# A change to a kernel

A Trainium2 kernel in Tile for eight cores. Each change is traced through the code before it is run; then its result is given, and at the end why.

## The inputs

From the reference program:

~~~python
kernel_name = 'mk_seq_postln_d1_jaxref_r8_bb4353'
~~~

The reference program's inputs, by name, type and shape, before any split over the cores:

~~~text
L0_attn_x: bfloat16 [2, 1024, 256]
L0_attn_Wq: bfloat16 [256, 2048]
L0_attn_Wk: bfloat16 [256, 512]
L0_attn_Wv: bfloat16 [256, 512]
L0_attn_Wo: bfloat16 [2048, 256]
L0_attn_head_scale: bfloat16 [1, 16, 1, 1]
L0_ffn_gamma: bfloat16 [256]
L0_ffn_beta: bfloat16 [256]
L0_ffn_mu: bfloat16 [256, 16, 128]
L0_ffn_scale: bfloat16 [1]
L0_ffn_W1: bfloat16 [16, 256, 64]
L0_ffn_b1: bfloat16 [16, 64]
L0_ffn_W2: bfloat16 [16, 64, 256]
L0_ffn_b2: bfloat16 [16, 256]
~~~

## The kernel

This version passes the check below.

~~~python
import contextlib
import math
import ml_dtypes
import numpy as np
from concourse import bass, mybir
from concourse.kernels.custom_comms.operand import DstId, remote_transfer
from concourse.libnrt import (
    TRN2_NUM_CORES_PER_NODE,
    PhysicalAddress,
    get_dma_mask_from_physical,
    logical_to_physical_core_id,
)
BF = mybir.dt.bfloat16
F32 = mybir.dt.float32
I32 = mybir.dt.int32
AF = mybir.ActivationFunctionType
ALU = mybir.AluOpType
AX = mybir.AxisListType
NODE = TRN2_NUM_CORES_PER_NODE
ARMS = 4 * NODE
LN_EPS = 1e-5
L2_EPS = 1e-12
GROUPS = [list(range(8))]
HEADS = ("core_b", "hbm")
def input_shard_spec():
    return {
        "L0_attn_x": ("core_a", None, None),
        "L0_attn_Wq": (None, HEADS),
        "L0_attn_Wk": (None, HEADS),
        "L0_attn_Wv": (None, HEADS),
        "L0_attn_Wo": (HEADS, None),
        "L0_attn_head_scale": (None, HEADS, None, None),
        "L0_ffn_mu": (None, HEADS, None),
        "L0_ffn_W1": (HEADS, None, None),
        "L0_ffn_b1": (HEADS, None),
        "L0_ffn_W2": (HEADS, None, None),
        "L0_ffn_b2": (HEADS, None),
    }
def _phys(node_parity):
    return [logical_to_physical_core_id(l, node_parity, trn_type="TRN2") for l in range(NODE)]
def _engines(src, dst, taken, count):
    free = get_dma_mask_from_physical(src, dst) & ~taken
    mine = [e for e in range(16) if free >> e & 1][:count]
    assert len(mine) == count
    return sum(1 << e for e in mine)
def group_send(tc, cc, sem, src_of, dst_of, own=None, local=None):
    for arm in tc.SwitchCoreId([mybir.EngineType.Pool], n=ARMS):
        phys = _phys(arm.node_id_4 & 1)
        lg = arm.logical % NODE
        me, taken, transfers = lg % 4, 0, []
        for r in range(4):
            if r == me:
                continue
            pd = phys[lg - me + r]
            mask = _engines(phys[lg], pd, taken, 4)
            taken |= mask
            pa = PhysicalAddress.from_phys(pd)
            transfers.append(
                remote_transfer(
                    dst_ids=[DstId(rid=pa.rid, pnc=pa.pnc)],
                    dma_engine_mask=mask,
                    remote_sem=sem.sem,
                    src=src_of(r),
                    dst=dst_of((me - r) % 4),
                )
            )
        cc.remote_dma_fused(transfers, local_sem=local)
        if own is not None:
            own(me)
GOT = 12
SAFE_SCORE = 60.0
SAFE_LOGIT = 40.0
def root_send(tc, cc, sem, src, dst_of, acquire, local=None):
    for arm in tc.SwitchCoreId([mybir.EngineType.Pool], n=ARMS):
        phys = _phys(arm.node_id_4 & 1)
        lg = arm.logical % NODE
        me = lg % 8
        pd = phys[lg - me]
        pa = PhysicalAddress.from_phys(pd)
        cc.remote_dma_fused(
            [
                remote_transfer(
                    dst_ids=[DstId(rid=pa.rid, pnc=pa.pnc)],
                    dma_engine_mask=_engines(phys[lg], pd, 0, 8),
                    remote_sem=sem.sem,
                    src=src,
                    dst=dst_of(me),
                )
            ],
            local_sem=local,
        )
        if me == 0:
            cc.wait_inc(sem, 64, acquire=[acquire])
def kernel(tc, ins, outs):
    nc = tc.nc
    N, D, DH, H = 1024, 256, 128, 4
    SCALE = 1.0 / math.sqrt(DH)
    x = ins["L0_attn_x"][:, :, :].flatten_outer_dims()
    out = outs[0][:, :, :].flatten_outer_dims()
    half = DH // 2
    inv_freq = 1.0 / 10000.0 ** (np.arange(0, DH, 2, dtype=np.float64) / DH)
    ang = np.arange(N, dtype=np.float64)[None, :] * inv_freq[:, None]
    ang = np.concatenate([ang[:, :512], ang[:, 512:]], axis=0)
    cs_np = np.stack([np.cos(ang), np.sin(ang)], axis=1)
    cs_d = nc.inline_tensor(cs_np.astype(ml_dtypes.bfloat16), name="rope_cs")
    with contextlib.ExitStack() as es:
        es.enter_context(
            tc.manual_schedule(
                engines={
                    mybir.EngineType.PE,
                    mybir.EngineType.Activation,
                    mybir.EngineType.DVE,
                    mybir.EngineType.Pool,
                    mybir.EngineType.SP,
                }
            )
        )
        cst = es.enter_context(tc.sbuf_pool(name="cst", bufs=1))
        wk = es.enter_context(tc.sbuf_pool(name="wk", bufs=2))
        big = es.enter_context(tc.psum_pool(name="big", bufs=2))
        sm = es.enter_context(tc.psum_pool(name="sm", bufs=4))
        V, A, G, PE = nc.vector, nc.scalar, nc.gpsimd, nc.tensor
        def mm(o, l, r, start=True, stop=True):
            PE.matmul(o, l, r, start=start, stop=stop)
        rsv = [cst.tile([128, 3, D], BF, name=f"rsv{c}") for c in range(2)]
        rso0 = [cst.tile([128, D], BF, name=f"own{c}") for c in range(2)]
        rxl = [cst.tile([128, 3, 257], F32, name=f"rxl{c}") for c in range(2)]
        rmu = cst.tile([128, 3, 2, 512], BF, name="rmu")
        rso = [cst.tile([128, 3, 2, D], BF, name=f"rso{q}") for q in range(2)]
        fin = cst.tile([128, 8, 2, D // 2], F32, name="fin")
        xs = cst.tile([128, 8, D], BF, name="xs")
        wq = cst.tile([128, 2, 512], BF, name="wq")
        wkk = cst.tile([128, 2, DH], BF, name="wkk")
        wv = cst.tile([128, 2, DH], BF, name="wv")
        csk = cst.tile([128, 2, 512], BF, name="csk")
        mus = cst.tile([128, 2, 512], BF, name="mus")
        xo = cst.tile([128, 2, D], BF, name="xo")
        wo = cst.tile([128, H, D], BF, name="wo")
        hs = cst.tile([128, H], BF, name="hs")
        gam = cst.tile([128, D], BF, name="gam")
        bet = cst.tile([128, D], BF, name="bet")
        scl = cst.tile([128, 1], BF, name="scl")
        w1 = cst.tile([128, 2, 4, 64], BF, name="w1")
        w2 = cst.tile([128, 2, D], BF, name="w2")
        b1 = cst.tile([128, 2], BF, name="b1")
        b2 = cst.tile([1, 4, D], BF, name="b2")
        xv = x.rearrange("(t p) d -> p t d", p=128)
        ld = nc.sync.dma_start
        ld(out=xs[:, 0:4, :], in_=xv[:, 0:4, :])
        A.dma_start(out=wkk[:], in_=ins["L0_attn_Wk"][:, :].rearrange("(k p) m -> p k m", p=128))
        ld(out=xs[:, 4:8, :], in_=xv[:, 4:8, :])
        A.dma_start(out=csk[:], in_=cs_d[:, :, :])
        A.dma_start(out=wq[:], in_=ins["L0_attn_Wq"][:, :].rearrange("(k p) m -> p k m", p=128))
        ld(out=wv[:], in_=ins["L0_attn_Wv"][:, :].rearrange("(k p) m -> p k m", p=128))
        ld(out=mus[:], in_=ins["L0_ffn_mu"][:, :, :].rearrange("(k p) e s -> p k (e s)", p=128))
        ld(out=scl[:], in_=ins["L0_ffn_scale"][:].partition_broadcast(128))
        ld(out=hs[:], in_=ins["L0_attn_head_scale"][:, :, :, :].rearrange("a h b c -> (a b c h)").partition_broadcast(128))
        ld(out=wo[:], in_=ins["L0_attn_Wo"][:, :].rearrange("(h p) m -> p h m", p=128))
        rank4 = nc.sync.partition_id() % 4
        for c in range(2):
            ld(out=xo[:, c, :], in_=x[bass.ds(rank4 * 128 + c * 512, 128), :])
        ld(out=gam[:], in_=ins["L0_ffn_gamma"][:].partition_broadcast(128))
        ld(out=bet[:], in_=ins["L0_ffn_beta"][:].partition_broadcast(128))
        for k in range(2):
            ld(out=w1[:, k], in_=ins["L0_ffn_W1"][:, k * 128 : (k + 1) * 128, :].rearrange("e p h -> p e h"))
        for q in range(2):
            ld(out=w2[:, q, :], in_=ins["L0_ffn_W2"][2 * q : 2 * q + 2, :, :].rearrange("e h d -> (e h) d"))
            ld(out=b1[:, q : q + 1], in_=ins["L0_ffn_b1"][2 * q : 2 * q + 2, :].rearrange("e h -> (e h)").unsqueeze(1))
        ld(out=b2[:], in_=ins["L0_ffn_b2"][:, :].unsqueeze(0))
        ones = cst.tile([128, 256], BF, name="ones")
        V.memset(ones[:], 1.0)
        idt = cst.tile([128, 128], BF, name="idt")
        G.affine_select(idt[:], ones[:, 0:128], pattern=[[1, 128]], base=0, channel_multiplier=-1, compare_op=ALU.is_equal, fill=0.0)
        onesf = cst.tile([128, 128], F32, name="onesf")
        V.memset(onesf[:], 1.0)
        idf = cst.tile([128, 128], F32, name="idf")
        G.affine_select(idf[:], onesf[:], pattern=[[1, 128]], base=0, channel_multiplier=-1, compare_op=ALU.is_equal, fill=0.0)
        mh = cst.tile([128, 8], F32, name="mh")
        V.memset(mh[:], -0.5)
        lnc = cst.tile([128, 2, 2], F32, name="lnc")
        V.memset(lnc[:, 0, 0:1], 1.0 + LN_EPS)
        V.memset(lnc[:, 0, 1:2], 1.0)
        V.memset(lnc[:, 1, 0:1], LN_EPS * LN_EPS)
        V.memset(lnc[:, 1, 1:2], LN_EPS)
        v = cst.tile([128, 8, 129], BF, name="v")
        V.memset(v[:, :, 128:129], 1.0)
        G.memset(fin[:], 0.0)
        oslow = cst.tile([128, H, N // 2], F32, name="oslow")
        G.memset(oslow[:], 0.0)
        oslow = oslow[:].rearrange("p h n -> p (h n)").bitcast(BF).rearrange("p (h n) -> p h n", h=H)
        blk2 = cst.tile([128, 2], BF, name="blk2")
        V.memset(blk2[:], 0.0)
        V.memset(blk2[0:64, 0:1], 1.0)
        V.memset(blk2[64:128, 1:2], 1.0)
        P = {(c, p): cst.tile([128, 4 * c + 4, 2, 512], BF, name=f"P{c}{p}") for c in range(2) for p in range(2)}
        slow_l = P[0, 0][:].rearrange("p j a i -> p (j a i)").bitcast(F32)
        slow_p = P[0, 1][:, 0:2].rearrange("p j a i -> p (j a i)")
        slow_t = P[0, 1][:, 2].rearrange("p a (n t) -> p (a n) t", t=128)
        slow_s = cst.tile([128, 4], F32, name="slow_s")
        finb = fin[:].rearrange("p r c d -> p (r c d)").bitcast(BF).rearrange("p (r c d) -> p r c d", r=8, c=2)
        cc = es.enter_context(
            tc.collective(
                replica_groups=GROUPS,
                shared_outs=[*[t[:] for t in rsv], *[t[:] for t in rxl], rmu[:], *[t[:] for t in rso], fin[:]],
                sems=12,
            )
        )
        S_RS, S_XL, S_MU, S_SO, S_FIN = (0, 1), (2, 3), 4, (5, 8), (6, 7)
        S_LOC = (9, 10, 11)
        def warm(ps, n):
            for _ in range(n):
                mm(ps[:, 0:256], ones[:, 0:128], ones[:])
        xT = cst.tile([128, 2, N], BF, name="xT")
        wp = sm.tile([128, 512], F32, name="wp", tag="m")
        warm(wp, 13)
        for q in range(4):
            pt = sm.tile([128, 2, 256], BF, name="pt", tag="m")
            for t in range(2):
                for k in range(2):
                    PE.transpose(pt[:, k, t * 128 : (t + 1) * 128], xs[:, 2 * q + t, k * 128 : (k + 1) * 128], idt[:])
            dst = xT[:, :, q * 256 : (q + 1) * 256]
            if q % 2:
                A.activation(dst, pt[:], AF.Copy)
            else:
                V.tensor_copy(dst, pt[:])
        csq = [cst.tile([128, 2, 512], BF, name=f"csq{c}") for c in range(2)]
        for hh in range(2):
            V.tensor_copy(csq[0][64 * hh : 64 * hh + 64], csk[0:64])
        wqd = cst.tile([128, 2, 2, 2, 2, 64], BF, name="wqd")
        for k in range(2):
            src = wq[:, k].rearrange("p (q a z d) -> p q a z d", q=2, a=2, z=2)
            for z in range(2):
                V.tensor_copy(wqd[:, k, 0, z], src[:, 0, :, z, :])
        for hh in range(2):
            G.tensor_copy(csq[1][64 * hh : 64 * hh + 64], csk[64:128])
        for k in range(2):
            src = wq[:, k].rearrange("p (q a z d) -> p q a z d", q=2, a=2, z=2)
            for z in range(2):
                G.tensor_copy(wqd[:, k, 1, z], src[:, 1, :, z, :])
        qrt = cst.tile([128, 2, 2, N], BF, name="qr")
        qr = [qrt[:, p] for p in range(2)]
        kc = cst.tile([128, 2, 512], BF, name="kc")
        kd = cst.tile([128, 2, 512], BF, name="kd")
        def q_proj(p, c, wide=False, defer=False):
            e = wk.tile([128, 2, 512], BF, name="e", bufs=4)
            if wide:
                ps = big.tile([128, 2, 512], F32, name="ps", tag="b")
                pss = [ps[:, z, :] for z in range(2)]
            else:
                pss = [sm.tile([128, 512], F32, name="pq", tag="m")[:] for z in range(2)]
            for z in range(2):
                for k in range(2):
                    mm(pss[z], wqd[:, k, p, z].rearrange("p a d -> p (a d)"), xT[:, k, c * 512 : c * 512 + 512], start=k == 0, stop=k == 1)
                if not wide and not (defer and z):
                    A.activation(e[:, z, :], pss[z], AF.Copy)
            if wide:
                A.activation(e[:], ps[:], AF.Copy)
            return (e, pss) if defer else e
        class Rope:
            def __init__(self, p, c, e):
                self.e, self.cs, self.dst = e, csq[c], qr[p][:, :, c * 512 : c * 512 + 512]
                self.t = wk.tile([128, 2, 512], BF, name="t")
                self.u = wk.tile([128, 2, 512], BF, name="u")
            def mul(self, pool=False):
                e, cs = self.e, self.cs
                V.tensor_tensor(out=self.t[:], in0=e[:], in1=cs[:, 0, :].unsqueeze(1).to_broadcast([128, 2, 512]), op=ALU.mult)
                if pool:
                    for z in (1, 0):
                        G.tensor_tensor(out=self.u[:, z], in0=e[:, z], in1=cs[:, 1, :], op=ALU.mult)
                else:
                    V.tensor_tensor(out=self.u[:], in0=e[:], in1=cs[:, 1, :].unsqueeze(1).to_broadcast([128, 2, 512]), op=ALU.mult)
                return self
            def add(self):
                V.tensor_tensor(out=self.dst[:, 0], in0=self.t[:, 0, :], in1=self.u[:, 1, :], op=ALU.subtract)
                V.tensor_tensor(out=self.dst[:, 1], in0=self.t[:, 1, :], in1=self.u[:, 0, :], op=ALU.add)
        def q_rope(p, c, e):
            Rope(p, c, e).mul().add()
        def v_proj(q):
            pv = sm.tile([128, 4, 128], F32, name="pv", tag="m")
            for t in range(4):
                for k in range(2):
                    j = 4 * q + t
                    mm(pv[:, t, :], xT[:, k, j * 128 : (j + 1) * 128], wv[:, k, :], start=k == 0, stop=k == 1)
            A.activation(v[:, 4 * q : 4 * q + 4, 0:128], pv[:], AF.Copy)
        psk = big.tile([128, 2, 512], F32, name="ps", tag="b")
        for z in range(2):
            for k in range(2):
                for c in range(2):
                    mm(psk[64 * c : 64 * c + 64, z, :], wkk[:, k, z * 64 : z * 64 + 64], xT[:, k, c * 512 : c * 512 + 512], start=k == 0, stop=k == 1)
        ke = wk.tile([128, 2, 512], BF, name="ke", bufs=1)
        kt = wk.tile([128, 2, 512], BF, name="t")
        ku = wk.tile([128, 2, 512], BF, name="u")
        for z in range(2):
            A.activation(ke[:, z], psk[:, z], AF.Copy)
            V.tensor_tensor(out=kt[:, z], in0=ke[:, z], in1=csk[:, 0, :], op=ALU.mult)
            V.tensor_tensor(out=ku[:, z], in0=ke[:, z], in1=csk[:, 1, :], op=ALU.mult)
        e00 = q_proj(0, 0, wide=True)
        e01 = q_proj(0, 1)
        v_proj(0)
        e11 = q_proj(1, 1)
        v_proj(1)
        e10, pss10 = q_proj(1, 0, defer=True)
        V.tensor_tensor(out=kc[:, 0], in0=kt[:, 0], in1=ku[:, 1], op=ALU.subtract)
        V.tensor_tensor(out=kc[:, 1], in0=kt[:, 1], in1=ku[:, 0], op=ALU.add)
        V.tensor_copy(kd[64:128], kc[0:64])
        Rope(0, 0, e00).mul(pool=True).add()
        sqs = {}
        def square(name, e, eng):
            sqs[name] = P[1, 1][:, len(sqs)]
            eng.tensor_tensor(out=sqs[name], in0=e[:], in1=e[:], op=ALU.mult)
        oT = cst.tile([128, H, N], BF, name="oT")
        prt = [cst.tile([128, 4, D], BF, name=f"prt{c}") for c in range(2)]
        def scores(c, p, j):
            off = max(0, j * 128 - c * 512)
            ps = big.tile([128, 2, 512], F32, name="ps", tag="b")
            jc, jj = j // 4, (j % 4) * 128
            for z in range(2):
                for a in range(2):
                    r = slice(64 * a, 64 * a + 64)
                    kt = kc if a == jc else kd
                    mm(ps[:, a, off:512], kt[r, z, jj : jj + 128], qr[p][r, z, c * 512 + off : c * 512 + 512], start=z == 0, stop=z == 1)
            A.activation(P[c, p][:, j, :, off:512], ps[:, :, off:512], AF.Exp, scale=SCALE)
            if j >= 4 * c:
                blk = P[c, p][:, j, :, off : off + 128]
                G.affine_select(blk, blk, pattern=[[0, 2], [1, 128]], base=0, channel_multiplier=-1, compare_op=ALU.is_ge, fill=0.0)
        class Av:
            def __init__(self, c, p, ib):
                self.c, self.p, self.ib = c, p, ib
                self.po = sm.tile([128, 2, 129], F32, name="po", tag="m")
            def half(self, a):
                c, ib = self.c, self.ib
                last = 4 * c + ib
                for j in range(last + 1):
                    mm(self.po[:, a, :], P[c, self.p][:, j, a, ib * 128 : (ib + 1) * 128], v[:, j, :], start=j == 0, stop=j == last)
                return self
            def norm(self, act=False):
                rz = wk.tile([128, 2], F32, name="rz")
                V.reciprocal(rz[:].unsqueeze(2), self.po[:, :, 128:129])
                on = wk.tile([128, 2, 128], BF, name="on", bufs=8)
                if act:
                    for a in range(2):
                        A.activation(on[:, a, :], self.po[:, a, 0:128], AF.Copy, scale=rz[:, a : a + 1])
                    return on
                V.tensor_tensor(out=on[:], in0=self.po[:, :, 0:128], in1=rz[:].unsqueeze(2).to_broadcast([128, 2, 128]), op=ALU.mult)
                return on
        def av_mm(c, p, ib):
            return Av(c, p, ib).half(0).half(1)
        def av(c, p, ib, act=False):
            return av_mm(c, p, ib).norm(act)
        def otr(c, p, i2, ons):
            pt = sm.tile([128, 2, 256], BF, name="pt", tag="m")
            for ii in range(2):
                for a in range(2):
                    PE.transpose(pt[:, a, ii * 128 : (ii + 1) * 128], ons[ii][:, a, :], idt[:])
            n0 = c * 512 + i2 * 256
            dst = oT[:, 2 * p : 2 * p + 2, n0 : n0 + 256]
            V.tensor_tensor(out=dst, in0=pt[:], in1=oslow[:, 2 * p : 2 * p + 2, n0 : n0 + 256], op=ALU.add)
        def wo_mm(c, i2):
            pw = sm.tile([128, 2, D], F32, name="pw", tag="m")
            order = [(ii, h) for hp in range(2) for ii in range(2) for h in (2 * hp, 2 * hp + 1)]
            for n, (ii, h) in enumerate(order):
                n0 = c * 512 + (2 * i2 + ii) * 128
                mm(pw[:, ii, :], oT[:, h, n0 : n0 + 128], wos[:, h, :], start=n == 0, stop=n == 7)
            return pw
        def send_rs(c):
            group_send(
                tc,
                cc,
                cc.sems[S_RS[c]],
                lambda r: prt[c][:, r, :],
                lambda k: rsv[c][:, k - 1, :],
                own=lambda me: G.tensor_copy(rso0[c][:], prt[c][:, me, :]),
                local=cc.sems[S_LOC[1]] if c == 0 else None,
            )
            cc.wait_inc(cc.sems[S_RS[c]], GOT, acquire=[rsv[c][:]])
        y = cst.tile([128, 2, D], F32, name="y")
        xnT = cst.tile([128, 2, 2, 128], BF, name="xnT")
        snd = [cst.tile([128, 257], F32, name=f"snd{c}") for c in range(2)]
        class Norm:
            def __init__(self, c):
                self.c = c
                self.sb = snd[c][:].bitcast(BF)
                self.xl = self.sb[:, 0:256]
                self.rn = snd[c][:, 256:257]
            def alloc(self):
                self.z = sm.tile([128, D], F32, name="z", tag="m")
            def stats(self):
                c, z = self.c, self.z
                mm(z[:], idt[:], xo[:, c, :], stop=False)
                mm(z[:], idt[:], rso0[c][:], start=False, stop=False)
                for r in range(3):
                    mm(z[:], idt[:], rsv[c][:, r, :], start=False, stop=r == 2)
                st = wk.tile([128, 6], F32, name="st")
                self.mv = mv = wk.tile([128, 2], F32, name="mv")
                V.bn_stats(st[:], z[:])
                V.bn_aggr(mv[:], st[:])
                vv = wk.tile([128, 2], F32, name="vv")
                self.rr = rr = wk.tile([128, 2], F32, name="rr")
                V.scalar_tensor_tensor(out=vv[:], in0=lnc[:, 0], scalar=mv[:, 1:2], in1=lnc[:, 1], op0=ALU.mult, op1=ALU.add)
                G.tensor_tensor(out=rr[:], in0=vv[:], in1=mh[:, 0:2], op=ALU.pow)
                self.tg = wk.tile([128, D], F32, name="tg")
                V.scalar_tensor_tensor(out=self.tg[:], in0=z[:], scalar=mv[:, 0:1], in1=gam[:], op0=ALU.subtract, op1=ALU.mult)
            def rows(self):
                V.scalar_tensor_tensor(out=self.xl, in0=self.tg[:], scalar=self.rr[:, 0:1], in1=bet[:], op0=ALU.mult, op1=ALU.add)
                sq = wk.tile([128, D], BF, name="sq")
                ss = wk.tile([128, 1], F32, name="ss")
                V.scalar_tensor_tensor(out=sq[:], in0=self.xl, scalar=1.0, in1=self.xl, op0=ALU.mult, op1=ALU.mult, accum_out=ss[:])
                V.tensor_scalar(out=ss[:], in0=ss[:], scalar1=L2_EPS * L2_EPS, scalar2=None, op0=ALU.max)
                G.tensor_tensor(out=self.rn, in0=ss[:], in1=mh[:, 0:1], op=ALU.pow)
            def flip(self):
                pt = sm.tile([128, 2, 128], BF, name="pt", tag="m")
                for k in range(2):
                    PE.transpose(pt[:, k, :], self.sb[:, k * 128 : (k + 1) * 128], idt[:])
                V.tensor_copy(self.sb[:, 256:512], pt[:].rearrange("p k n -> p (k n)"))
            def send(self):
                c = self.c
                group_send(tc, cc, cc.sems[S_XL[c]], lambda r: snd[c][:], lambda k: rxl[c][:, k - 1, :])
                cc.wait_inc(cc.sems[S_XL[c]], GOT, acquire=[rxl[c][:]])
            def rest(self):
                V.tensor_scalar(out=y[:, self.c, :], in0=self.z[:], scalar1=self.mv[:, 0:1], scalar2=self.rr[:, 1:2], op0=ALU.subtract, op1=ALU.mult)
                self.xn = wk.tile([128, D], BF, name="xn")
                V.tensor_scalar(out=self.xn[:], in0=self.xl, scalar1=self.rn, scalar2=None, op0=ALU.mult)
            def flip_xn(self):
                pt = sm.tile([128, 2, 128], BF, name="pt", tag="m")
                for k in range(2):
                    PE.transpose(pt[:, k, :], self.xn[:, k * 128 : (k + 1) * 128], idt[:])
                V.tensor_copy(xnT[:, :, self.c, :], pt[:])
        ET = cst.tile([128, 16, 2, 128], BF, name="ET")
        zn = cst.tile([128, 2], F32, name="zn")
        def combine_logits(c, s):
            pl = sm.tile([128, 4, 128], F32, name="pl", tag="m")
            for e in range(4):
                for k in range(2):
                    mm(pl[:, e, :], (rmu[:, s - 1] if s else mun[:])[:, k, e * 128 : (e + 1) * 128], xnT[:, k, c, :], start=k == 0, stop=k == 1)
            A.activation(ET[:, 4 * s : 4 * s + 4, c, :], pl[:], AF.Exp)
        def combine_norm(c):
            pz = sm.tile([128, 1], F32, name="pz", tag="m")
            for s in range(16):
                mm(pz[:], ET[:, s, c, :], ones[:, 0:1], start=s == 0, stop=s == 15)
            V.reciprocal(zn[:, c : c + 1], pz[:])
        mun = cst.tile([128, 2, 512], BF, name="mun")
        wos = cst.tile([128, H, D], BF, name="wos")
        msq = wk.tile([128, 2, 512], BF, name="msq", bufs=1)
        rs = wk.tile([128, 4], F32, name="rs")
        rsh = wk.tile([128, 2, 4], BF, name="rsh")
        r01 = Rope(0, 1, e01).mul(pool=True)
        V.tensor_copy(e10[:, 1, :], pss10[1])
        r01.add()
        for j in range(4):
            scores(0, 0, j)
        G.tensor_copy(kd[0:64], kc[64:128])
        square("e11", e11, G)
        square("k", ke, V)
        square("e00", e00, V)
        square("e01", e01, V)
        scores(1, 0, 0)
        scores(1, 0, 1)
        ons0 = [av(0, 0, 0), av(0, 0, 1)]
        q_rope(1, 1, e11)
        scores(1, 0, 2)
        ons0.append(av(0, 0, 2))
        square("e10", e10, V)
        scores(1, 0, 3)
        ons0.append(av(0, 0, 3))
        otr(0, 0, 0, ons0[0:2])
        pq = sm.tile([128, 5, 4, 2], F32, name="pq", tag="m")
        def row_sums(n, name):
            for b in range(4):
                for z in range(2):
                    mm(pq[:, n, b, :], sqs[name][:, z, b * 128 : (b + 1) * 128], blk2[:], start=z == 0, stop=z == 1)
        for n, name in enumerate(("k", "e00", "e01")):
            row_sums(n, name)
        scores(1, 0, 4)
        otr(0, 0, 1, ons0[2:4])
        row_sums(3, "e11")
        row_sums(4, "e10")
        mxs = cst.tile([128, 2], F32, name="mxs")
        pqf = pq[:].rearrange("p n b a -> p (n b a)")
        V.tensor_reduce(out=mxs[:, 0:1], in_=pqf[:, 0:8], axis=AX.X, op=ALU.max)
        V.tensor_reduce(out=mxs[:, 1:2], in_=pqf[:, 8:40], axis=AX.X, op=ALU.max)
        mxr = cst.tile([1, 2], F32, name="mxr")
        G.tensor_reduce(out=mxr[:], in_=mxs[:], axis=AX.C, op=ALU.max)
        bnd = cst.tile([1, 2], F32, name="bnd")
        V.tensor_tensor(out=bnd[:, 0:1], in0=mxr[:, 0:1], in1=mxr[:, 1:2], op=ALU.mult)
        V.tensor_tensor(out=bnd[:, 1:2], in0=scl[0:1], in1=scl[0:1], op=ALU.mult)
        safe = cst.tile([1, 2], I32, name="safe")
        V.tensor_scalar(out=safe[:, 0:1], in0=bnd[:, 0:1], scalar1=(SAFE_SCORE / SCALE) ** 2, scalar2=None, op0=ALU.is_le)
        V.tensor_scalar(out=safe[:, 1:2], in0=bnd[:, 1:2], scalar1=SAFE_LOGIT**2, scalar2=None, op0=ALU.is_le)
        V.tensor_tensor(out=msq[:], in0=mus[:], in1=mus[:], op=ALU.mult)
        scores(1, 0, 5)
        scores(1, 0, 6)
        ons = [av(1, 0, 0)]
        scores(1, 0, 7)
        scores(1, 1, 0)
        ons.append(av(1, 0, 1))
        pn = sm.tile([128, 4], F32, name="pn", tag="m")
        for s in range(4):
            for k in range(2):
                mm(pn[:, s : s + 1], msq[:, k, s * 128 : (s + 1) * 128], ones[:, 0:1], start=k == 0, stop=k == 1)
        nrm = wk.tile([128, 4], F32, name="nrm")
        V.tensor_scalar(out=nrm[:], in0=pn[:], scalar1=L2_EPS * L2_EPS, scalar2=None, op0=ALU.max)
        G.tensor_tensor(out=rs[:], in0=nrm[:], in1=mh[:, 0:4], op=ALU.pow)
        scores(1, 1, 1)
        scores(1, 1, 2)
        engines = [mybir.EngineType.PE, mybir.EngineType.Activation, mybir.EngineType.DVE, mybir.EngineType.Pool, mybir.EngineType.SP]
        def load_flag(n):
            return nc.values_load(safe[0:1, n : n + 1], engines=engines, min_val=0, max_val=1, skip_runtime_bounds_check_because="a comparison gives 0 or 1")
        safe_scores = load_flag(0)
        def shifted_exp(dst, src, z_out):
            nm = slow_s[:, 0:1]
            V.tensor_reduce(out=nm, in_=src, axis=AX.X, op=ALU.max)
            V.tensor_scalar(out=nm, in0=nm, scalar1=-1.0, scalar2=None, op0=ALU.mult)
            A.activation(dst, src, AF.Exp, bias=nm, accum_out=z_out)
        with tc.If(safe_scores < 1):
            q_rope(1, 0, e10)
            mask = P[1, 0][:, 0:2].rearrange("p j a i -> p (j a i)")[:, 0:1920]
            V.memset(mask, 0.0)
            G.affine_select(mask, mask, pattern=[[-1, 1920]], base=896, channel_multiplier=1, compare_op=ALU.is_ge, fill=-3.0e38)
            qb = P[0, 1][:, 3].rearrange("p a i -> p (a i)")[:, 0:512].rearrange("p (q z t) -> p q z t", q=2, z=2)
            with tc.For_i(0, N, 128) as i0:
                V.tensor_copy(qb, qrt[:, :, :, bass.ds(i0, 128)])
                for h in range(H):
                    p, a = divmod(h, 2)
                    r = slice(64 * a, 64 * a + 64)
                    ps = big.tile([128, 2, 512], F32, name="ps", tag="b")
                    for jc in range(2):
                        for z in range(2):
                            mm(ps[:, jc, :], qb[r, p, z, :], (kc if a == jc else kd)[r, z, :], start=z == 0, stop=z == 1)
                    L = slow_l[:, 0:N]
                    V.scalar_tensor_tensor(out=L, in0=ps[:].rearrange("p c j -> p (c j)"), scalar=SCALE, in1=mask[:, bass.ds(896 - i0, N)], op0=ALU.mult, op1=ALU.add)
                    shifted_exp(slow_p[:, 0:N], L, slow_s[:, 1:2])
                    V.reciprocal(slow_s[:, 2:3], slow_s[:, 1:2])
                    V.tensor_scalar(out=slow_p[:, 0:N], in0=slow_p[:, 0:N], scalar1=slow_s[:, 2:3], scalar2=None, op0=ALU.mult)
                    for j in range(8):
                        pt = sm.tile([128, 128], BF, name="pt", tag="m")
                        PE.transpose(pt[:], slow_p[:, j * 128 : (j + 1) * 128], idt[:])
                        V.tensor_copy(slow_t[:, j, :], pt[:])
                    po = sm.tile([128, 128], F32, name="po", tag="m")
                    for j in range(8):
                        mm(po[:], v[:, j, 0:128], slow_t[:, j, :], start=j == 0, stop=j == 7)
                    V.tensor_copy(oslow[:, h, bass.ds(i0, 128)], po[:])
            V.memset(v[:, :, 0:128], 0.0)
            V.memset(qrt[:], 0.0)
            V.memset(e10[:], 0.0)
            V.memset(P[1, 0][:], 1.0)
            V.memset(P[1, 1][:, 0:3], 1.0)
            for on in ons:
                V.memset(on[:], 0.0)
            V.tensor_copy(oT[:, 0:2, 0:512], oslow[:, 0:2, 0:512])
        V.tensor_tensor(out=rs[:], in0=rs[:], in1=scl[:].to_broadcast([128, 4]), op=ALU.mult)
        V.tensor_copy(rsh[:, 0], rs[:])
        V.tensor_tensor(out=rsh[:, 1], in0=rs[:], in1=rsh[:, 0], op=ALU.subtract)
        ons.append(av(1, 0, 2))
        scores(1, 1, 3)
        otr(1, 0, 0, ons[0:2])
        prs = sm.tile([128, 512], F32, name="prs", tag="m")
        for s in range(4):
            for l in range(2):
                mm(prs[:, s * 128 : (s + 1) * 128], rsh[:, l, s : s + 1].to_broadcast([128, 128]), idt[:], start=l == 0, stop=l == 1)
        scores(1, 1, 4)
        V.tensor_tensor(out=mun[:], in0=mus[:], in1=prs[:].unsqueeze(1).to_broadcast([128, 2, 512]), op=ALU.mult)
        G.tensor_tensor(out=wos[:], in0=wo[:], in1=hs[:].unsqueeze(2).to_broadcast([128, H, D]), op=ALU.mult)
        ons.append(av(1, 0, 3))
        q_rope(1, 0, e10)
        scores(1, 1, 5)
        otr(1, 0, 1, ons[2:4])
        scores(1, 1, 6)
        ons = [av(1, 1, 0)]
        scores(1, 1, 7)
        group_send(tc, cc, cc.sems[S_MU], lambda r: mun[:], lambda k: rmu[:, k - 1])
        cc.wait_inc(cc.sems[S_MU], GOT, acquire=[rmu[:]])
        ons.append(av(1, 1, 1))
        scores(0, 1, 0)
        ons.append(av(1, 1, 2))
        otr(1, 1, 0, ons[0:2])
        scores(0, 1, 1)
        ons.append(av(1, 1, 3, True))
        pw = wo_mm(1, 0)
        A.activation(prt[1][:, 0:2, :], pw[:], AF.Copy)
        scores(0, 1, 2)
        otr(1, 1, 1, ons[2:4])
        ons1 = [av(0, 1, 0)]
        pw = wo_mm(1, 1)
        V.tensor_copy(prt[1][:, 2, :], pw[:, 0, :])
        A.activation(prt[1][:, 3, :], pw[:, 1, :], AF.Copy)
        send_rs(1)
        nB, nA = Norm(1), Norm(0)
        scores(0, 1, 3)
        ons1 += [av(0, 1, 1, True), av(0, 1, 2)]
        otr(0, 1, 0, ons1[0:2])
        ons1.append(av(0, 1, 3, True))
        pw0 = wo_mm(0, 0)
        otr(0, 1, 1, ons1[2:4])
        A.activation(prt[0][:, 0:2, :], pw0[:], AF.Copy)
        nB.alloc()
        nB.stats()
        pw1 = wo_mm(0, 1)
        V.tensor_copy(prt[0][:, 2, :], pw1[:, 0, :])
        A.activation(prt[0][:, 3, :], pw1[:, 1, :], AF.Copy)
        send_rs(0)
        nB.rows()
        nB.flip()
        nB.send()
        nB.rest()
        nB.flip_xn()
        si = big.tile([128, 2, 512], F32, name="si", tag="b")
        pzs = sm.tile([128, 4], F32, name="pzs", tag="m")
        def rows_of(c, r):
            return rxl[c][:, r - 1, :] if r else snd[c][:]
        def dispatch_logits(c, r):
            row = rows_of(c, r).bitcast(BF)
            pl = sm.tile([128, 512], F32, name="pl", tag="m")
            for k in range(2):
                mm(pl[:], row[:, 256 + 128 * k : 384 + 128 * k], mun[:, k, :], start=k == 0, stop=k == 1)
            E = wk.tile([128, 512], BF, name="E", bufs=4)
            A.activation(E[:], pl[:], AF.Exp, scale=rows_of(c, r)[:, 256:257])
            return E
        def dispatch_sum(c, r, E, first, last):
            row = rows_of(c, r).bitcast(BF)
            for ex in range(4):
                mm(pzs[:, ex : ex + 1], E[:, ex * 128 : (ex + 1) * 128], ones[:, 0:1], start=first and ex == 0, stop=last and ex == 3)
            for k in range(2):
                mm(si[:, k, :], row[:, k * 128 : (k + 1) * 128], E[:], start=first, stop=last)
        def combine_slots(c, slots, of, first, last):
            for n, (s, rhs) in enumerate(zip(slots, of)):
                mm(pcs[c][:], ET[:, s, c, :], rhs, start=first and n == 0, stop=last and n == len(slots) - 1)
        combine_logits(1, 0)
        combine_logits(1, 1)
        safe_logits = load_flag(1)
        nA.alloc()
        nA.stats()
        combine_logits(1, 2)
        combine_logits(1, 3)
        E0 = dispatch_logits(1, 0)
        nA.rows()
        nA.flip()
        nA.send()
        nA.rest()
        E1 = dispatch_logits(1, 1)
        dispatch_sum(1, 0, E0, True, False)
        combine_norm(1)
        E2 = dispatch_logits(1, 2)
        dispatch_sum(1, 1, E1, False, False)
        E3 = dispatch_logits(1, 3)
        dispatch_sum(1, 2, E2, False, False)
        nA.flip_xn()
        E0 = dispatch_logits(0, 0)
        dispatch_sum(1, 3, E3, False, False)
        b1f = cst.tile([128, 2], F32, name="b1f")
        V.tensor_copy(b1f[:], b1[:])
        dispatch_sum(0, 0, E0, False, False)
        E1, E2, E3 = [dispatch_logits(0, r) for r in (1, 2, 3)]
        dispatch_sum(0, 1, E1, False, False)
        dispatch_sum(0, 2, E2, False, False)
        dispatch_sum(0, 3, E3, False, True)
        dmy = cst.tile([128, 2], F32, name="dmy")
        A.activation(dmy[:], b1f[:], AF.Gelu)
        sT = cst.tile([128, 2, 512], BF, name="sT")
        rz4 = cst.tile([128, 4], F32, name="rz4")
        rzh = cst.tile([128, 2, 4], BF, name="rzh")
        rzs = cst.tile([128, 2, 128], F32, name="rzs")
        hn = cst.tile([128, 2, 128], F32, name="hn")
        hT = cst.tile([128, 2, 128], BF, name="hT")
        so = cst.tile([128, 2, 2, D], BF, name="so")
        V.reciprocal(rz4[:], pzs[:])
        V.tensor_copy(rzh[:, 0], rz4[:])
        V.tensor_tensor(out=rzh[:, 1], in0=rz4[:], in1=rzh[:, 0], op=ALU.subtract)
        V.tensor_copy(sT[:, :, 0:256], si[:, :, 0:256])
        prz = sm.tile([128, 2, 128], F32, name="prz", tag="m")
        for q in range(2):
            for l in range(2):
                for e in range(2):
                    ex = 2 * q + e
                    mm(prz[64 * e : 64 * e + 64, q, :], rzh[:, l, ex : ex + 1].to_broadcast([128, 64]), idt[:], start=l == 0, stop=l == 1)
        A.activation(rzs[:], prz[:], AF.Copy)
        A.activation(sT[:, :, 256:512], si[:, :, 256:512], AF.Copy)
        with tc.If(safe_logits < 1):
            blocks = [(c, r) for c in (1, 0) for r in range(4)]
            LT = slow_l[:, 0:1024].rearrange("p (n t) -> p n t", n=8)
            with tc.For_i(0, 512, 128) as s0:
                for n, (c, r) in enumerate(blocks):
                    row = rows_of(c, r).bitcast(BF)
                    pl = sm.tile([128, 128], F32, name="pl", tag="m")
                    for k in range(2):
                        mm(pl[:], row[:, 256 + 128 * k : 384 + 128 * k], mun[:, k, bass.ds(s0, 128)], start=k == 0, stop=k == 1)
                    ls = slow_l[:, 1024:1152]
                    V.tensor_scalar(out=ls, in0=pl[:], scalar1=rows_of(c, r)[:, 256:257], scalar2=None, op0=ALU.mult)
                    pt = sm.tile([128, 128], F32, name="pt", tag="m")
                    PE.transpose(pt[:], ls, idf[:])
                    V.tensor_copy(LT[:, n, :], pt[:])
                shifted_exp(slow_p[:, 0:1024], slow_l[:, 0:1024], slow_s[:, 1:2])
                V.reciprocal(slow_s[:, 2:3], slow_s[:, 1:2])
                V.tensor_scalar(out=slow_p[:, 0:1024], in0=slow_p[:, 0:1024], scalar1=slow_s[:, 2:3], scalar2=None, op0=ALU.mult)
                for n in range(8):
                    pt = sm.tile([128, 128], BF, name="pt", tag="m")
                    PE.transpose(pt[:], slow_p[:, n * 128 : (n + 1) * 128], idt[:])
                    V.tensor_copy(slow_t[:, n, :], pt[:])
                for k in range(2):
                    po = sm.tile([128, 128], F32, name="po", tag="m")
                    for n, (c, r) in enumerate(blocks):
                        mm(po[:], rows_of(c, r).bitcast(BF)[:, k * 128 : (k + 1) * 128], slow_t[:, n, :], start=n == 0, stop=n == 7)
                    V.tensor_copy(sT[:, k, bass.ds(s0, 128)], po[:])
            V.memset(rzs[:], 1.0)
            A.activation(dmy[:], b1f[:], AF.Gelu)
        psos = []
        def b2_row(q):
            pso = big.tile([128, 2, 512], F32, name="pso", tag="b")
            psos.append(pso)
            for e in range(2):
                mm(pso[:, e, 0:D], ones[0:1, 0:128], b2[0:1, 2 * q + e, :], stop=False)
        b2_row(0)
        for q in range(2):
            ph = sm.tile([128, 128], F32, name="ph", tag="m")
            for k in range(2):
                for e in range(2):
                    ex = 2 * q + e
                    mm(ph[64 * e : 64 * e + 64, :], w1[:, k, ex, :], sT[:, k, ex * 128 : (ex + 1) * 128], start=k == 0, stop=k == 1)
            V.tensor_tensor(out=hn[:, q], in0=ph[:], in1=rzs[:, q], op=ALU.mult)
            A.activation(hT[:, q, :], hn[:, q, :], AF.Gelu, bias=b1f[:, q : q + 1])
        b2_row(1)
        for q in range(2):
            pso = psos[q]
            for e in range(2):
                mm(pso[:, e, 0:D], hT[64 * e : 64 * e + 64, q, :], w2[64 * e : 64 * e + 64, q, :], start=False)
            if q == 0:
                V.tensor_copy(so[:, q], pso[:, :, 0:D])
            else:
                A.activation(so[:, q], pso[:, :, 0:D], AF.Copy)
            group_send(tc, cc, cc.sems[S_SO[q]], lambda r: so[:, q], lambda k: rso[q][:, k - 1], local=cc.sems[S_LOC[0]] if q == 0 else None)
            cc.wait_inc(cc.sems[S_SO[q]], GOT, acquire=[rso[q][:]])
        for s in range(4):
            combine_logits(0, s)
        own = [so[:, ex // 2, ex % 2, :] for ex in range(4)]
        combine_norm(0)
        with tc.If(safe_logits < 1):
            for c in (1, 0):
                for s in range(4):
                    pl = sm.tile([128, 512], F32, name="pl", tag="m")
                    for k in range(2):
                        mm(pl[:], xnT[:, k, c, :], (rmu[:, s - 1] if s else mun[:])[:, k, :], start=k == 0, stop=k == 1)
                    V.tensor_copy(slow_l[:, s * 512 : (s + 1) * 512], pl[:])
                shifted_exp(slow_p, slow_l, slow_s[:, 1:2])
                V.reciprocal(zn[:, c : c + 1], slow_s[:, 1:2])
                for s in range(16):
                    pt = sm.tile([128, 128], BF, name="pt", tag="m")
                    PE.transpose(pt[:], slow_p[:, s * 128 : (s + 1) * 128], idt[:])
                    V.tensor_copy(ET[:, s, c, :], pt[:])
        pcs = {c: sm.tile([128, D], F32, name="pc", tag="m") for c in (1, 0)}
        combine_slots(1, range(4), own, True, False)
        combine_slots(0, range(4), own, True, False)
        for c in (1, 0):
            for q in range(2):
                slots = [4 + 4 * r + 2 * q + e for r in range(3) for e in range(2)]
                combine_slots(c, slots, [rso[q][:, r, e, :] for r in range(3) for e in range(2)], False, q == 1)
        o, mv, vv, rr, res = {}, {}, {}, {}, {}
        for c in (1, 0):
            o[c] = wk.tile([128, D], F32, name=f"o{c}")
            V.scalar_tensor_tensor(out=o[c][:], in0=pcs[c][:], scalar=zn[:, c : c + 1], in1=y[:, c, :], op0=ALU.mult, op1=ALU.add)
            st = wk.tile([128, 6], F32, name="st")
            mv[c] = wk.tile([128, 2], F32, name=f"mv{c}")
            V.bn_stats(st[:], o[c][:])
            V.bn_aggr(mv[c][:], st[:])
            vv[c] = wk.tile([128, 1], F32, name=f"vv{c}")
            rr[c] = wk.tile([128, 1], F32, name=f"rr{c}")
            V.tensor_scalar(out=vv[c][:], in0=mv[c][:, 1:2], scalar1=LN_EPS, scalar2=None, op0=ALU.add)
            G.tensor_tensor(out=rr[c][:], in0=vv[c][:], in1=mh[:, 0:1], op=ALU.pow)
        for c in (1, 0):
            res[c] = cst.tile([128, D], BF, name=f"res{c}")
            V.tensor_scalar(out=res[c][:], in0=o[c][:], scalar1=mv[c][:, 0:1], scalar2=rr[c][:], op0=ALU.subtract, op1=ALU.mult)
            root_send(
                tc,
                cc,
                cc.sems[S_FIN[c]],
                res[c][:],
                lambda me: finb[:, me, c, :],
                finb[:, :, c, :],
                local=cc.sems[S_LOC[2]] if c == 1 else None,
            )
        cc.wait_inc(cc.sems[S_LOC[0]], GOT, acquire_for_writing=[so[:, 0]], block_collective=True)
        cc.wait_inc(cc.sems[S_LOC[1]], GOT, acquire_for_writing=[prt[0][:]], block_collective=True)
        cc.wait_inc(cc.sems[S_LOC[2]], 8, acquire_for_writing=[res[1][:]], block_collective=True)
        ov = out.rearrange("(b c g p) d -> c p b g d", b=2, c=2, g=4)
        for c in (1, 0):
            for b in range(2):
                (nc.sync if b == 0 else nc.scalar).dma_start(out=ov[c, :, b], in_=finb[:, 4 * b : 4 * b + 4, c, :])
~~~

## The check

Each version is built for the chip and then run in the instruction-level simulator with its race detector on. The run must end, and the outputs must be finite and agree with the reference within bounds. A version can fail by a data race, a semaphore race, a deadlock, NaN or inf, wrong values, a read of memory that it has not written, or a refusal by the build. The simulator fills memory that was never written with NaN and refuses most reads of bytes that still belong to an earlier tile. Tile gives a tile its slot at its first write; tiles of one tag take their slots in the order in which the code first writes them, while other ready work may be reordered; a deadlock over slots is found when the kernel is built.

## Change 1, to the kernel above

~~~diff
--- before.py
+++ after.py
@@ -398,6 +398,8 @@
                 self.rr = rr = wk.tile([128, 2], F32, name="rr")
                 V.scalar_tensor_tensor(out=vv[:], in0=lnc[:, 0], scalar=mv[:, 1:2], in1=lnc[:, 1], op0=ALU.mult, op1=ALU.add)
                 G.tensor_tensor(out=rr[:], in0=vv[:], in1=mh[:, 0:2], op=ALU.pow)
+            def centre(self):
+                c, z, mv = self.c, self.z, self.mv
                 self.tg = wk.tile([128, D], F32, name="tg")
                 V.scalar_tensor_tensor(out=self.tg[:], in0=z[:], scalar=mv[:, 0:1], in1=gam[:], op0=ALU.subtract, op1=ALU.mult)
             def rows(self):
@@ -597,10 +599,14 @@
         pw1 = wo_mm(0, 1)
         V.tensor_copy(prt[0][:, 2, :], pw1[:, 0, :])
         A.activation(prt[0][:, 3, :], pw1[:, 1, :], AF.Copy)
+        nB.centre()
         send_rs(0)
         nB.rows()
+        idle = big.tile([128, 512], F32, name="idle", tag="b")
+        warm(idle, 8)
         nB.flip()
         nB.send()
+        warm(idle, 9)
         nB.rest()
         nB.flip_xn()
         si = big.tile([128, 2, 512], F32, name="si", tag="b")
@@ -624,18 +630,19 @@
         def combine_slots(c, slots, of, first, last):
             for n, (s, rhs) in enumerate(zip(slots, of)):
                 mm(pcs[c][:], ET[:, s, c, :], rhs, start=first and n == 0, stop=last and n == len(slots) - 1)
+        nA.alloc()
+        nA.stats()
+        nA.centre()
         combine_logits(1, 0)
         combine_logits(1, 1)
         safe_logits = load_flag(1)
-        nA.alloc()
-        nA.stats()
+        E0 = dispatch_logits(1, 0)
         combine_logits(1, 2)
-        combine_logits(1, 3)
-        E0 = dispatch_logits(1, 0)
         nA.rows()
         nA.flip()
         nA.send()
         nA.rest()
+        combine_logits(1, 3)
         E1 = dispatch_logits(1, 1)
         dispatch_sum(1, 0, E0, True, False)
         combine_norm(1)
@@ -655,6 +662,18 @@
         dispatch_sum(0, 3, E3, False, True)
         dmy = cst.tile([128, 2], F32, name="dmy")
         A.activation(dmy[:], b1f[:], AF.Gelu)
+        def slow_combine(c):
+            for s in range(4):
+                pl = sm.tile([128, 512], F32, name="pl", tag="m")
+                for k in range(2):
+                    mm(pl[:], xnT[:, k, c, :], (rmu[:, s - 1] if s else mun[:])[:, k, :], start=k == 0, stop=k == 1)
+                V.tensor_copy(slow_l[:, s * 512 : (s + 1) * 512], pl[:])
+            shifted_exp(slow_p, slow_l, slow_s[:, 1:2])
+            V.reciprocal(zn[:, c : c + 1], slow_s[:, 1:2])
+            for s in range(16):
+                pt = sm.tile([128, 128], BF, name="pt", tag="m")
+                PE.transpose(pt[:], slow_p[:, s * 128 : (s + 1) * 128], idt[:])
+                V.tensor_copy(ET[:, s, c, :], pt[:])
         sT = cst.tile([128, 2, 512], BF, name="sT")
         rz4 = cst.tile([128, 4], F32, name="rz4")
         rzh = cst.tile([128, 2, 4], BF, name="rzh")
@@ -662,10 +681,12 @@
         hn = cst.tile([128, 2, 128], F32, name="hn")
         hT = cst.tile([128, 2, 128], BF, name="hT")
         so = cst.tile([128, 2, 2, D], BF, name="so")
+        idle2 = big.tile([128, 512], F32, name="idle", tag="b")
         V.reciprocal(rz4[:], pzs[:])
         V.tensor_copy(rzh[:, 0], rz4[:])
         V.tensor_tensor(out=rzh[:, 1], in0=rz4[:], in1=rzh[:, 0], op=ALU.subtract)
         V.tensor_copy(sT[:, :, 0:256], si[:, :, 0:256])
+        warm(idle2, 3)
         prz = sm.tile([128, 2, 128], F32, name="prz", tag="m")
         for q in range(2):
             for l in range(2):
@@ -701,6 +722,7 @@
                         mm(po[:], rows_of(c, r).bitcast(BF)[:, k * 128 : (k + 1) * 128], slow_t[:, n, :], start=n == 0, stop=n == 7)
                     V.tensor_copy(sT[:, k, bass.ds(s0, 128)], po[:])
             V.memset(rzs[:], 1.0)
+            slow_combine(1)
             A.activation(dmy[:], b1f[:], AF.Gelu)
         psos = []
         def b2_row(q):
@@ -722,34 +744,21 @@
             pso = psos[q]
             for e in range(2):
                 mm(pso[:, e, 0:D], hT[64 * e : 64 * e + 64, q, :], w2[64 * e : 64 * e + 64, q, :], start=False)
-            if q == 0:
-                V.tensor_copy(so[:, q], pso[:, :, 0:D])
-            else:
-                A.activation(so[:, q], pso[:, :, 0:D], AF.Copy)
+            V.tensor_copy(so[:, q], pso[:, :, 0:D])
             group_send(tc, cc, cc.sems[S_SO[q]], lambda r: so[:, q], lambda k: rso[q][:, k - 1], local=cc.sems[S_LOC[0]] if q == 0 else None)
             cc.wait_inc(cc.sems[S_SO[q]], GOT, acquire=[rso[q][:]])
+        A.activation(dmy[:, 0:1], ones[:, 0:1], AF.Exp)
         for s in range(4):
             combine_logits(0, s)
         own = [so[:, ex // 2, ex % 2, :] for ex in range(4)]
+        pcs = {c: sm.tile([128, D], F32, name="pc", tag="m") for c in (1, 0)}
+        combine_slots(1, range(4), own, True, False)
         combine_norm(0)
         with tc.If(safe_logits < 1):
+            slow_combine(0)
+        combine_slots(0, range(4), own, True, False)
+        for q in range(2):
             for c in (1, 0):
-                for s in range(4):
-                    pl = sm.tile([128, 512], F32, name="pl", tag="m")
-                    for k in range(2):
-                        mm(pl[:], xnT[:, k, c, :], (rmu[:, s - 1] if s else mun[:])[:, k, :], start=k == 0, stop=k == 1)
-                    V.tensor_copy(slow_l[:, s * 512 : (s + 1) * 512], pl[:])
-                shifted_exp(slow_p, slow_l, slow_s[:, 1:2])
-                V.reciprocal(zn[:, c : c + 1], slow_s[:, 1:2])
-                for s in range(16):
-                    pt = sm.tile([128, 128], BF, name="pt", tag="m")
-                    PE.transpose(pt[:], slow_p[:, s * 128 : (s + 1) * 128], idt[:])
-                    V.tensor_copy(ET[:, s, c, :], pt[:])
-        pcs = {c: sm.tile([128, D], F32, name="pc", tag="m") for c in (1, 0)}
-        combine_slots(1, range(4), own, True, False)
-        combine_slots(0, range(4), own, True, False)
-        for c in (1, 0):
-            for q in range(2):
                 slots = [4 + 4 * r + 2 * q + e for r in range(3) for e in range(2)]
                 combine_slots(c, slots, [rso[q][:, r, e, :] for r in range(3) for e in range(2)], False, q == 1)
         o, mv, vv, rr, res = {}, {}, {}, {}, {}
@@ -764,9 +773,15 @@
             rr[c] = wk.tile([128, 1], F32, name=f"rr{c}")
             V.tensor_scalar(out=vv[c][:], in0=mv[c][:, 1:2], scalar1=LN_EPS, scalar2=None, op0=ALU.add)
             G.tensor_tensor(out=rr[c][:], in0=vv[c][:], in1=mh[:, 0:1], op=ALU.pow)
+            if c == 1:
+                nb = wk.tile([128, 1], F32, name="nb")
+                G.tensor_scalar(out=nb[:], in0=mv[1][:, 0:1], scalar1=rr[1][:], scalar2=-1.0, op0=ALU.mult, op1=ALU.mult)
         for c in (1, 0):
             res[c] = cst.tile([128, D], BF, name=f"res{c}")
-            V.tensor_scalar(out=res[c][:], in0=o[c][:], scalar1=mv[c][:, 0:1], scalar2=rr[c][:], op0=ALU.subtract, op1=ALU.mult)
+            if c == 1:
+                A.activation(res[1][:], o[1][:], AF.Identity, bias=nb[:], scale=rr[1][:])
+            else:
+                V.tensor_scalar(out=res[c][:], in0=o[c][:], scalar1=mv[c][:, 0:1], scalar2=rr[c][:], op0=ALU.subtract, op1=ALU.mult)
             root_send(
                 tc,
                 cc,
~~~

### Trace

1. The diff, hunk by hunk.
 - `Norm.stats` is split. The `tg` step becomes `centre` (reads `z`, `mv`, `gam`).
 - `nB.centre()` now sits after the `prt[0]` copies. `idle` (tag "b") gets 8 and then 9 warm matmuls around `nB.flip`/`nB.send`.
 - `nA.alloc/stats/centre` move ahead of `combine_logits(1, 0)`. `dispatch_logits(1, 0)` moves up and `combine_logits(1, 3)` moves after `nA.rest`.
 - `slow_combine(c)` is defined from the old slow block (tag "m", `slow_l`, `slow_p`, `zn`, `ET`).
 - `idle2` (tag "b") gets 3 warm matmuls after the `rzh` work.
 - `slow_combine(1)` goes into the first logits `If`, before the Gelu load.
 - Both `so` copies go to VectorE, and a dummy Exp into `dmy` is added.
 - `pcs` and the first `combine_slots(1, ...)` move before the second `If`, which keeps only `slow_combine(0)`. The q and c loops swap.
 - `nb` is added on Pool, and `res[1]` is made on ScalarE.

2. `centre`. Does `tg` exist before `rows` reads it? For B the order is stats, centre, `send_rs(0)`, rows. For A it is stats, centre, ..., rows. `self.mv` is set in `stats`. The tags `mv`, `rr` and `tg` have two buffers and two users (B, A); the final loop uses `mv1`, `rr1` and so on. `z` of B is released only after `rest`, which is later still. This closes.

3. `idle` in tag "b". The pool has 2 slots of `[128, 2, 512]` F32, two banks each, so 4 banks; with the four one-bank "m" slots that is 8. The earlier occupants are `scores(0,1,2)` and `scores(0,1,3)`, both read by their Exp before this point. `idle` takes one slot at `warm(idle, 8)` and keeps it through `warm(idle, 9)`. `si` is first written in `dispatch_sum(1, 0, E0, True, False)`, with the other slot free. The warm operands are `ones`, filled by `V.memset(ones[:], 1.0)`; the output is 256 fp32 columns, inside one bank. Nobody reads the tile, and its last accessor is the PE itself.

4. Could `idle2` with `si` and the two `pso` tiles deadlock? First writes run `si`, `idle2`, `pso0`, `pso1`. `si` holds one slot and `idle2` takes the one `idle` left. `pso0` needs one of the two: `idle2` ends with its third matmul, and `si` ends with the two `sT` copies, which stand before `b2_row(0)`. `pso1` takes the other. No copy of `si` depends on a later PE instruction, so every wait points backwards. The `If` between uses only "m" tiles. No cycle.

5. Do stale has_written bits from the warm matmuls harm `si` or `pso`? `si` has `start=first` on both k, each in its own bank. `b2_row` uses the default `start=True` per e, again one bank each. The Trainium skill's PSUM page says a first matmul clears the bits of the bank and quadrants it writes. This closes.

6. `nA.stats` earlier. Its matmuls need `rso0[0]` and `rsv[0]`, from `send_rs(0)`, which every core issues before this place and which needs only `prt[0]`. Does any peer's send depend on something after this core's `nA.stats`? `send_rs(0)` and `nB.send` both precede it in every core's order. No cross-core cycle.

7. Tag "m" slots through this stretch, with `z_A` live until `nA.rest`. The first writes are `z_A`, `pl(1,0)`, `pl(1,1)`, `pl` of E0, `pl(1,2)`, `pt` of flip. Each `pl` is drained by an Exp, so at most `z_A` plus three live tiles share 4 slots. If slots were a strict ring, the fifth tile would meet `z_A`. The earlier code already wrote `z_A`, `pl`, `pl`, `pl`, `pt` before `rest`, and `pzs` lives across more than ten tiles, so a slot goes to whichever is free. After `rest`: `pl(1,3)`, `pl` of E1, then `pzs`.

8. Do readers of `ET[:, :, 1]` still come after its writers? `combine_logits(1, 3)` writes entries 12 to 15 before `combine_norm(1)`, which sums s = 0 to 15. E has 4 buffers: E0 lives until `dispatch_sum(1, 0)`, with only E1 made between.

9. `slow_combine(1)` in the first `If`. It reads `xnT[:, :, 1]` (from `nB.flip_xn`), `mun`, and `rmu`, whose wait stands much earlier. It rewrites `zn[:, 1:2]` and all 16 `ET[:, s, 1]`; no later line writes those, since the later calls of `combine_logits`, `combine_norm` and `slow_combine` are for c = 0. `slow_l` is 2048 fp32 and `slow_p` 2048 bf16, matching four 512-wide pieces; the `For_i` body is done with both. `shifted_exp` leaves Exp in use, and the following Gelu line reloads.

10. `pcs` across the second `If`. `pcs[1]` is first written by the `own` slots, then stays open while `pz`, `pl` and `pt` cycle in the three other "m" slots. `pcs[0]` is first written after the `If`. Does the open group lose bits? Another tile is another bank, and a first matmul clears only its own bank. `ET[:, :, 0]` is rewritten before `combine_slots(0, ...)` reads it, and `zn[0]` is overwritten after `combine_norm(0)`.

11. Swapped loops. For q=0: c=1, c=0; for q=1: c=1, c=0 with `last` true. Each `pcs[c]` gets 4 + 6 + 6 = 16 slots, started once. `rso[0]` and `rso[1]` are acquired before.

12. The `so` copies and dummy Exp. VectorE may read PSUM; both halves are written before their sends. `dmy[:, 0:1]` has no reader, and `ones` is written.

13. `nb`. Pool reads `mv[1]` and `rr[1]`, both SBUF fp32 `[128, 1]`, so the ban on PSUM is kept. `rr[1]` comes from the Pool instruction just before. The Trainium skill's GPSIMD page warns only of reading partitions another core wrote; here each core reads its own 16 partitions, and Tile tracks the dependency. Value: mean·rr·(−1).

14. `A.activation(res[1][:], o[1][:], AF.Identity, bias=nb[:], scale=rr[1][:])`. The ScalarE page gives func(scale·in + bias) with `[128, 1]` pointers, so this is rr·o − mean·rr, equal to (o − mean)·rr. `root_send` on Pool takes `res[1]` as `src`, tracked from its new writer; the semaphore counts 64 and 8 are unchanged.

15. Weighing. No semaphore, send size or local count changes. The riskiest new access is `pcs[1]` held open across the `If`, closed by its own bank and three remaining "m" slots. Next is the "b" rotation, closed by `sT` copies ahead of `b2_row(0)`. The expectation is a pass, with small doubt over the mixed pointer and immediate scalars on Pool, on which the Trainium skill does not say.

Verdict before the run: it passes the check (chance of passing: 88 in 100).

### Result

The version deadlocked.

~~~text
concourse.bass_interp.DeadlockException: Deadlock detected!
Tile pl_6313 (needed by I-6312, BassTileConditionalBlock from kernel.py::757) is waiting for a slot of tag 'm' of pool 'sm' (bufs=4); only 1 of that tag's slots is held (by pc_6288), but this control-flow block can't start until as many are free as its body uses.
If the tiles on a line above must be live at the same time, raise bufs= for their tag or give some of them another tag.
Core 0, ins I-6381, InstMatmult from kernel.py::124 deadlocked waiting for instruction I-6335, InstTensorCopy from kernel.py::676 to complete in instruction I-6381
Core 0, ins I-6381, InstMatmult from kernel.py::124 deadlocked waiting for instruction I-6379, InstMatmult from kernel.py::675 to start in instruction I-6381
Core 0, ins I-6381, InstMatmult from kernel.py::124 deadlocked waiting for instruction I-6312, BassTileConditionalBlock from kernel.py::757 to start in instruction I-6381
Core 0, ins I-6382, InstMatmult from kernel.py::124 deadlocked waiting for instruction I-6338, InstTensorCopy from kernel.py::676 to complete in instruction I-6382
Core 0, ins I-6382, InstMatmult from kernel.py::124 deadlocked waiting for instruction I-6381, InstMatmult from kernel.py::124 to start in instruction I-6382
Core 0, ins I-6382, InstMatmult from kernel.py::124 deadlocked waiting for instruction I-6379, InstMatmult from kernel.py::675 to start in instruction I-6382
Core 0, ins I-6383, InstMatmult from kernel.py::124 deadlocked waiting for instruction I-6382, InstMatmult from kernel.py::124 to start in instruction I-6383
Core 0, ins I-6384, InstMatmult from kernel.py::124 deadlocked waiting for instruction I-6344, In
~~~

## Trying a fix

The message, whose last line is cut, says that the block I-6312 cannot start: `pl_6313` needs tag 'm', whose four slots have one holder, `pc_6288`, and the block needs as many free as its body uses. `slow_combine(0)` makes four `pl` and sixteen `pt` in that tag; three free slots did not suffice, so it needs all four. Change 1 writes `pcs[1]` by `combine_slots(1, range(4), own, True, False)` before this `If`. Its group closes only in the q == 1 `combine_slots` after the `If`, and its read follows, so the slot cannot be freed. With the body as it is, a repair must keep tag 'm' empty at the `If`. Tag "b" can hold the open sum: the body has no "b" tile, and both `pso` tiles are read before. This keeps the early partial sum. The first logits `If` also gained a body, but `pzs` and `prz` are read before it.

~~~diff
--- before.py
+++ after.py
@@ -752,5 +752,5 @@
             combine_logits(0, s)
         own = [so[:, ex // 2, ex % 2, :] for ex in range(4)]
-        pcs = {c: sm.tile([128, D], F32, name="pc", tag="m") for c in (1, 0)}
+        pcs = {c: big.tile([128, D], F32, name="pc", tag="b") for c in (1, 0)}
         combine_slots(1, range(4), own, True, False)
         combine_norm(0)
~~~

At the second logits `If` the `pl` and `pz` tiles have their readers in front of it, so all four "m" slots can come free. The two `pc` tiles follow `pso0` and `pso1` in the two "b" slots; both `so` copies precede them, and no later "b" tile exists. PSUM stays at eight banks, and each sum fits one bank. The remaining risk is a fault hidden behind the deadlock, such as the Pool scalars or a race, which looks small. Chance of passing: 90 in 100.

The patched version passed the check.

The run confirms that with both `pc` tiles in tag "b" the block gets its slots, and that no second fault lay behind it in the simulator; the patched version was not run on a chip. It cures the fault for the check and keeps the early partial sum. The order over "b" slots adds little: `combine_slots` reads both `so` halves anyway. Writing `pcs` after the `If` would mend it too, losing that early sum. The text before the patch says that the first logits `If` "also gained a body"; it had one, and gained only `slow_combine(1)`.

## Why change 1 failed

The deciding rule comes from the message: a control-flow block whose body makes all its tiles of a tag itself, as here, starts only when as many of that tag's slots are free at once as its body uses, so another tile of that tag that is live across the block counts against it even if the body's tiles could take turns in fewer. Before the change both `pc` tiles were first written after this `If`, so no "m" tile was live across it.

On a chip. The build stops while the instructions are being ordered, so no program exists and nothing reaches a chip.

The trace in hindsight. Step 10 went wrong. It said `pcs[1]` "stays open while `pz`, `pl` and `pt` cycle in the three other "m" slots". That treats the body of the `If` like straight-line code, where three free slots would do, since each `pl` and `pt` is drained by a copy. What was not checked is how a conditional block takes its slots; step 15 repeated the assumption as what closes the riskiest access.

The step had found the right tile and the right place. The printed code showed the counts, though the block's slot rule is given only by the message. Neither earlier `If` had an "m" tile live across it: before the first logits `If`, `prz` is drained by `A.activation(rzs[:], prz[:], AF.Copy)` and `pzs` by `V.reciprocal(rz4[:], pzs[:])`.

Step 7 also miscounts: `pzs` takes its slot at its first write in `dispatch_sum(1, 0, E0, True, False)`, and from there to `V.reciprocal(rz4[:], pzs[:])` eight "m" tiles are written, not more than ten. Eight still exceeds the four slots, so the step's conclusion holds.

Step 9's `slow_combine(1)` and step 4's tag "b" order stand unchanged in the patched version, which only adds the two `pc` tiles to tag "b" after `pso1`.

To carry over. When a change makes a tile live across a `tc.If` whose body makes all its tiles of that tag itself, count the slots that the body uses of that tag: by the message the block starts only when that many are free at once, even if the body's own tiles could take turns in fewer.
